# A change to a kernel

A Trainium2 kernel in raw Bass. Each change is traced through the code before it is run; then its result is given, and at the end why.

## The inputs

From the reference program:

~~~python
kernel_name = 'mk_vit_tower_postln_d2_tok_img768_r4_66b065'
~~~

The reference program's inputs, by name, type and shape:

~~~text
x: float32 [32, 3, 84, 84]
L0_tok_conv_w: float32 [192, 3, 16, 16]
L0_tok_conv_b: float32 [192]
L0_tok_pos_table: float32 [1024, 192]
L0_attn_Wq: float32 [192, 48]
L0_attn_Wkv: float32 [192, 384]
L0_attn_Wproj: float32 [192, 192]
L0_attn_bproj: float32 [192]
L0_ffn_Wg: float32 [192, 8]
L0_ffn_W1: float32 [8, 192, 768]
L0_ffn_b1: float32 [8, 768]
L0_ffn_W2: float32 [8, 768, 192]
L0_ffn_b2: float32 [8, 192]
L1_attn_Wq: float32 [192, 384]
L1_attn_Wk: float32 [192, 384]
L1_attn_Wv: float32 [192, 192]
L1_attn_lambda_p: float32 [12, 1, 1]
L1_attn_Wo: float32 [192, 192]
L1_attn_bo: float32 [192]
L1_ffn_Wg: float32 [8, 192]
L1_ffn_bg: float32 [8]
L1_ffn_Wqkv: float32 [576, 192]
L1_ffn_bqkv: float32 [576]
L1_ffn_Wproj: float32 [192, 192]
L1_ffn_bproj: float32 [192]
L1_ffn_A: float32 [8, 16, 192]
L1_ffn_ba: float32 [8, 16]
L1_ffn_Bm: float32 [8, 576, 16]
L1_ffn_bb: float32 [8, 576]
~~~

## The kernel

This version passes the check below. Parts that the changes do not touch are left out, as marked.

~~~python
from contextlib import ExitStack
import concourse.bass as bass
# ... lines 3 to 8 stand in the diff
AX = mybir.AxisListType
B, CIN, IMG, PATCH = 32, 3, 84, 16
SIDE = 32
NB = IMG // PATCH
N = NB * NB
T = B * N
C = 192
CA, CB = 128, C - 128
KP = CIN * PATCH * PATCH
KCH = KP // 128
TT = (T + 127) // 128
TP = TT * 128
PAIRS = (TT + 1) // 2
IG = 4
G = B // IG
GT = IG * N
HALF = T // 2
EPS = 1e-5
E, HID = 8, 768
HC = HID // 128
TOPK = 2
PICKS = TOPK * TT
NBLK = (TOPK * T - E) // 128 + E
NDYN = NBLK - E
THR = (T - 1) // 128
WBUF, XBUF, YBUF = 4, 4, 3
# ... lines 35 to 39 left out
KV = 2 * 128 + C
H1, D1 = 12, 16
HQ = 4
# ... lines 43 to 50 stand in the diff
       ("wqkv", 3 * C), ("wg2", E), ("wbm", 3 * C), ("wp2", C)]
W1B = [("wq1", 2 * C), ("wk1", 2 * C), ("wv1", C), ("wo1", C), ("wg2", E), ("wa2", 128), ("wqkv", 3 * C), ("wp2", C)]
def rows(t):
    return min(128, T - 128 * t)
def view(ap, dims):
    return bass.AP(tensor=ap.tensor, offset=ap.offset, ap=[list(ap.ap[0])] + [list(d) for d in dims])
def build(nc, io):
    with ExitStack() as ctx:
        def sb(name, shape, dt=F32, scope=ctx):
            return scope.enter_context(nc.sbuf_tensor(name, shape, dt))
        def sem(name):
            return ctx.enter_context(nc.semaphore(name))
        ps = ctx.enter_context(nc.psum_tensor("ps", [128, 8, 512], F32))
        consts = sb("consts", [128, sum(w for _, w in CONSTS)])
        w0a, w0b = (sb(n, [r, sum(w for _, w in cols)]) for n, r, cols in (("w0a", 128, W0A), ("w0b", CB + 1, W0B)))
        w1a, w1b = (sb(n, [r, sum(w for _, w in cols)]) for n, r, cols in (("w1a", 128, W1A), ("w1b", 104, W1B)))
        def col(pack, cols, name, r0=0, r1=None):
            at = 0
            for n, width in cols:
                if n == name:
                    return pack[r0:r1 if r1 else pack.shape[0], at:at + width]
                at += width
            raise KeyError(name)
        ident = col(consts, CONSTS, "ident")
        head_mask1 = col(consts, CONSTS, "mask1")
# ... lines 76 to 89 stand in the diff
        wo1a, wo1b = col(w1a, W1A, "wo1"), col(w1b, W1B, "wo1", 0, CB + 1)
        lam_raw = col(w1a, W1A, "lam")
        wg2b = col(w1b, W1B, "wg2", 0, CB + 1)
# ... lines 93 to 101 left out
        x_tok = sb("x_tok", [128, TT, C])
        h_tok = sb("h_tok", [128, TT, C])
# ... lines 104 to 107 left out
        xa = sb("xa", [CA, TP])
        xb = sb("xb", [CB + 1, TP])
        xpa = sb("xpa", [CA, 32 * B])
        xpb = sb("xpb", [104, 32 * B])
        gate_w = sb("gate_w", [128, 8, G, E])
# ... lines 113 to 131 left out
        with ExitStack() as moe:
            sb("below_wqk", [128, 2624], scope=moe)
            wqk_hi = sb("wqk_hi", [128, 4 * C], F32R, scope=moe)
            wqk_lo = sb("wqk_lo", [128, 4 * C], F32R, scope=moe)
            wqk_tail = sb("wqk_tail", [128, 4 * C], F32R, scope=moe)
# ... lines 137 to 145 left out
        ffn = ExitStack()
        w1t = sb("w1t", [128, WBUF, WCOLS], scope=ffn)
        w1u = sb("w1u", [TAILR, WBUF, HID], scope=ffn)
        with ExitStack() as first:
            pat = sb("pat", [128, KCH, T + C], scope=first)
# ... lines 151 to 174 stand in the diff
        hid = sb("hid", [128, 2, HID], scope=ffn)
        ys = sb("ys", [128, YBUF, C], scope=ffn)
        y2 = sb("y2", [128, TT, TOPK, C], scope=ffn)
# ... lines 178 to 186 left out
        wlate_in = sem("wlate_in")
        moec_in = sem("moec_in")
# ... lines 189 to 191 left out
        scattered = [sem(f"scattered{b}") for b in range(YBUF)]
        y2_in = [sem(f"y2_in{p}") for p in range(PAIRS)]
# ... lines 194 to 198 left out
        xT_ready = sem("xT_ready")
        xa_done, xb_done = sem("xa_done"), sem("xb_done")
# ... lines 201 to 209 left out
        summed = sem("summed")
        veps_ready, rstd_ready = sem("veps_ready"), sem("rstd_ready")
        x_ready = sem("x_ready")
        dve_chain = sem("dve_chain")
        x_cast, x_split, x_twice = sem("x_cast"), sem("x_split"), sem("x_twice")
        logits_ready, logits_read = sem("logits_ready"), sem("logits_read")
        shift_ready, gexp_ready, gates_ready = sem("shift_ready"), sem("gexp_ready"), sem("gates_ready")
        gT_ready, gT_done = sem("gT_ready"), sem("gT_done")
        gT_dve = sem("gT_dve")
# ... lines 219 to 225 stand in the diff
        y2_half = sem("y2_half")
        wqk_cast, wqk_split = sem("wqk_cast"), sem("wqk_split")
# ... lines 228 to 232 left out
        o1_ready, o1_done = sem("o1_ready"), sem("o1_done")
        ce_ready, ha_ready, ha_done, hw_done = sem("ce_ready"), sem("ha_ready"), sem("ha_done"), sem("hw_done")
# ... lines 235 to 240 stand in the diff
            whole = 512 // N
            cut = 512 - whole * N
            if j == 0:
                return [(view(dst[:, 0:1], [[32, whole], [1, N]]), view(src[:, 0:1], [[N, whole], [1, N]])),
                        (dst[:, 32 * whole:32 * whole + cut], src[:, whole * N:512])]
            rest = N - cut
            return [(dst[:, 32 * whole + cut:32 * whole + N], src[:, 0:rest]),
                    (view(dst[:, 32 * (whole + 1):32 * (whole + 1) + 1], [[32, B - whole - 1], [1, N]]),
                     view(src[:, rest:rest + 1], [[N, B - whole - 1], [1, N]]))]
# ... lines 250 to 258 left out
        XT_BANK, Y_BANK = [4, 5], [6, 7]
# ... lines 260 to 287 left out
        def _(sp):
            def load(dst, src, s):
                sp.dma_start(dst, src).then_inc(s, 16)
                return 16
# ... lines 292 to 308 left out
            for p in range(PAIRS):
                t0, t1 = 2 * p, min(2 * p + 2, TT)
                sp.wait_ge(x_ready, t1)
# ... lines 312 to 316 left out
            for j in range(E, NBLK):
                e = sp.value_load(blk_expert[0:1, j - E:j - E + 1], min_val=0, max_val=E - 1)
                load_block(j, e)
# ... lines 320 to 329 stand in the diff
            sp.wait_ge(out_sent, 16 * TT)
        @block.gpsimd
        def _(pool):
# ... lines 333 to 348 left out
            def rsqrt(layer):
                for pair in range(PAIRS):
                    ts = slice(2 * pair, min(2 * pair + 2, TT))
                    pool.wait_ge(veps_ready, PAIRS * layer + pair + 1)
                    pool.tensor_tensor(rstd[:, ts], veps[:, ts], neg_half[:, ts], ALU.pow).then_inc(rstd_ready, 1)
                    pool.wait_ge(rstd_ready, PAIRS * layer + pair + 1)
# ... lines 355 to 357 left out
            fill(v_bd[:, :, :, :], 0.0, vbd_zero)
            fill(p1[:, :, :, :, N:32], 0.0, vbd_zero)
# ... lines 360 to 370 stand in the diff
                    pool.wait_ge(xs_turned, j - XBUF + 1)
                pool.indirect_dma_start(xs[:, b, :], None, io["x_rows"], bass.IndirectOffsetOnAxis(from_row[:, j:j + 1], 0)).then_inc(gathered[b], 16)
            def scatter(j):
                b = j % YBUF
                pool.wait_ge(ys_done, j + 1)
                pool.indirect_dma_start(io["y_rows"], bass.IndirectOffsetOnAxis(to_row[:, j:j + 1], 0), ys[:, b, :], None).then_inc(scattered[b], 16)
            pool.wait_ge(rows_out, 16 * PAIRS)
            pool.wait_ge(from_ready, 1)
            for j in range(XBUF):
                gather(j)
            pool.wait_ge(to_ready, 1)
            for j in range(NBLK):
# ... lines 383 to 392 stand in the diff
            rsqrt(3)
        PREP = 11
# ... lines 395 to 398 left out
        def _(pe):
            def keep_busy(bank, n, width=128):
# ... lines 401 to 407 stand in the diff
                    if layer and t % 2 == 0:
                        keep_busy(spare[t // 2], 2)
                    if layer:
                        pe.wait_ge(x_ready, (layer - 1) * TT + t + 1)
                    else:
                        pe.wait_ge([x0_dve, x0_act][(t // 2) % 2], t // 4 + 1)
                    pe.transpose(ps[:, first + t // 4, at:at + n], x_tok[0:n, t, 0:CA], ident[0:n, 0:n])
                    pe.transpose(ps[0:CB, first + 2 + t // 4, at:at + n], x_tok[0:n, t, CA:C], ident[0:n, 0:n]).then_inc(xT_ready, 1)
# ... lines 416 to 425 left out
            for t in range(TT):
                pe.matmul(tok_bank(0, t), sel[:, 128 * t:128 * t + rows(t)], posb,
                          start=False, stop=True, skip_group_check=True).then_inc(conv_done, 1)
# ... lines 429 to 484 left out
            for t in range(TT):
# ... lines 486 to 490 left out
                    pe.wait_ge(o0_dve, 2)
                n = rows(t)
# ... lines 493 to 508 stand in the diff
                    pe.matmul(out, w_hi, x_hi[:, tok], start=True, stop=False)
                    pe.matmul(out, w_hi, x_lo[:, tok], start=False, stop=False)
                    pe.matmul(out, w_lo, x_hi[:, tok], start=False, stop=False)
                    pe.matmul(out, w_tail, xt_hi[:, tok], start=False, stop=False)
# ... lines 513 to 545 stand in the diff
                bank = XT_BANK[j % 2]
                pe.transpose(ps[:, bank, 0:128], xs[:, j % XBUF, 0:CA], ident)
                pe.transpose(ps[0:CB, bank, 128:256], xs[:, j % XBUF, CA:C], ident).then_inc(xs_turned, 1)
# ... lines 549 to 560 left out
            def block_out(j):
# ... lines 562 to 569 stand in the diff
                    mm = pe.matmul(ps[:, Y_BANK[use % 2], 0:C], hid[:, j % 2, 128 * k:128 * k + 128], w1t[:, b, HID + C * k:HID + C * k + C],
                                   start=(k == 0), stop=(k == HC - 1))
                mm.then_inc(y_ready, 1)
            def bias_out(p, use):
                pe.wait_ge(*Y_ENDS[use - 2])
# ... lines 575 to 581 left out
            for j in range(NBLK):
                if j + 2 < NBLK:
                    turn_rows(j + 2)
                if j + 1 < NBLK:
                    block_in(j + 1)
# ... lines 587 to 592 stand in the diff
                        mm = pe.matmul(ps[:, 4 + g // 2, 256 * (g % 2):256 * (g % 2) + C], padded(x, g), w,
                                       start=(start and n == 0 and g % 2 == 0), stop=(stop and n == len(terms) - 1), skip_group_check=True)
# ... lines 595 to 601 left out
            def attention(call, slots, wa, wb):
# ... lines 603 to 634 left out
                def project(t):
                    pe.wait_ge(o1_done, G * call + last_group(t) + 1)
                    if t >= 4 and t % 2 == 0:
                        pe.wait_ge(summed, PAIRS * (2 + call) + t // 2 - 1)
                    cols = slice(128 * t, 128 * t + rows(t))
                    out = ps[0:rows(t), PROJ_BANKS[t // 2], (t % 2) * C:(t % 2) * C + C]
                    pe.matmul(out, oa[:, cols], wa, start=True, stop=False)
                    pe.matmul(out, ob[:, cols], wb, start=False, stop=True).then_inc(proj_ready, 1)
# ... lines 643 to 656 left out
                for t in range(TT):
                    if last_group(t) + 4 > G + 2:
# ... lines 659 to 666 stand in the diff
            values(range(G), [(xpa, wv1a), (xpb[0:CB], wv1b)], True, True).then_inc(v_ready, 1)
            pe.wait_ge(wqk_split, 2)
            pe.wait_ge(x_split, 2)
            pe.wait_ge(x_twice, 1)
            for n_job, (kind, stack) in enumerate(QK_ORDER):
                at = (2 * C if kind == "k" else 0) + 128 * stack
                cols = slice(at, at + 128)
                if n_job >= 2:
                    pe.wait_ge(qk_act, n_job - 1)
                    pe.wait_ge(qk_dve, n_job - 1)
# ... lines 677 to 684 stand in the diff
            for g in range(G):
                pe.matmul(at_group(g, 0, C + E), padded(xpa, g), wvg2a, start=(g % 2 == 0), stop=False, skip_group_check=True)
                mm = pe.matmul(at_group(g, C, C + E), padded(xpb[0:CB + 1], g), wg2b, start=False, stop=True, skip_group_check=True)
            mm.then_inc(logits_ready, 1)
# ... lines 689 to 692 left out
            def first_term(n_job):
                c0, m = jobs[n_job]
                query_or_key(n_job, m, [(wqkva[:, c0:c0 + m], xpa)], True, False)
            def second_term(n_job):
                c0, m = jobs[n_job]
                query_or_key(n_job, m, [(wqkvb[:, c0:c0 + m], xpb)], False, False)
            def last_term(n_job):
                c0, m = jobs[n_job]
                query_or_key(n_job, m, [(wbm[:, c0:c0 + m], hwT)], False, True).then_inc(qk_ready, 1)
# ... lines 702 to 726 left out
        def _(act):
            def copy(out, in_):
# ... lines 729 to 739 stand in the diff
            act.wait_ge(conv_done, 4)
            copy(x_tok[:, 2:4, :], ps[:, 1, 0:2 * C]).then_inc(x0_act, 1)
            act.wait_ge(conv_done, 7)
            copy(x_tok[0:rows(6), 6, :], ps[0:rows(6), 3, 0:C]).then_inc(x0_act, 1)
            act.wait_ge(pool_set, PREP)
            channels_out(0, 4)
            for g in range(0, G, 2):
                act.wait_ge(kv_ready, g + 1)
                copy(k0[:, g, :], ps[:, g % 4, 0:256])
                for i in range(IG):
                    quad = slice(32 * i, 32 * i + 32)
                    ins = copy(v0[quad, g, i, :], ps[quad, g % 4, 256:KV])
                ins.then_inc(kv_act, 1)
            act.wait_ge(q0_ready, 2)
            for quad in (0, 2):
                ins = copy(*queries_out(quad))
            ins.then_inc(q0_act, 1)
            def a0T_out(r):
                act.wait_ge(a0T_ready, r + 1)
                copy(a0T[:, 4 * r:4 * r + 4, :], ps[:, 4 + r % 2, :]).then_inc(a0T_done, 1)
            for r in range(4):
                act.wait_ge(s0_ready, r + 1)
                for h in (2, 3):
                    ins = copy(*heads_out(h, r))
                ins.then_inc(s0_act, 1)
# ... lines 765 to 768 left out
            for half in range(2):
                act.wait_ge(o0_ready, half + 1)
                for out, in_ in reorder(2, half) + reorder(3, half):
                    ins = copy(out, in_)
                ins.then_inc(o0_act, 1)
# ... lines 774 to 780 stand in the diff
            gate_exp(0, TT)
            act.wait_ge(wlate_in, 32)
            copy(wqk_hi[:, :], wqk1a).then_inc(wqk_cast, 1)
            copy(wqk_tail[0:CB, :], wqk1b).then_inc(wqk_cast, 1)
            act.wait_ge(gT_ready, 1)
            copy(gatesT[:, 0:512], ps[0:E, 0, 0:512])
            copy(gatesT[:, 512:T], ps[0:E, 1, 0:T - 512]).then_inc(gT_done, 1)
            for j in range(NBLK):
# ... lines 789 to 791 left out
                z = view(ps[:, z_bank(j), 0:1], [[1, HID]])
                act.activation(hid[:, j % 2, :], z, ACT.Relu).then_inc(hid_done, 1)
# ... lines 794 to 800 stand in the diff
                    act.wait_ge(v_ready, call + 1)
# ... lines 802 to 807 left out
                for n_job, (kind, stack, m) in enumerate(kinds):
# ... lines 809 to 814 left out
                    if kind == "q":
                        copy(qT[0:m, stack, HALF:T], src).then_inc(qk_act, 1)
# ... lines 817 to 840 left out
            for n in range(2):
                act.wait_ge(ha_ready, n + 1)
                copy(adapted(n), ps[:, 2 + n, 0:HALF].rearrange("p (b n) -> p b n", n=N)).then_inc(ha_done, 1)
            act.wait_ge(gT_ready, 2)
            copy(xpb[96:104, 0:512], ps[0:E, 2, :]).then_inc(gT_done, 1)
            attention(1, [("q", 0, 128), ("k", 0, 128), ("kq", 1, 64)], 12)
        @block.vector
        def _(dve):
            links = [0]
            def link(ins):
                links[0] += 1
                ins.then_inc(dve_chain, 1)
                dve.wait_ge(dve_chain, links[0])
            def over(ap, n):
                return bass.AP(tensor=ap.tensor, offset=ap.offset, ap=[list(d) for d in ap.ap] + [[0, n]])
            dve.wait_ge(conv_done, 2)
            dve.tensor_copy(x_tok[:, 0:2, :], ps[:, 0, 0:2 * C]).then_inc(x0_dve, 1)
            dve.wait_ge(conv_done, 6)
# ... lines 859 to 865 stand in the diff
                        ins = dve.tensor_copy(out, in_)
                    ins.then_inc(xb_done, 1)
            dve.wait_ge(pool_set, PREP)
            channels_out(0, 4)
            for g in range(1, G, 2):
                dve.wait_ge(kv_ready, g + 1)
                dve.tensor_copy(k0[:, g, :], ps[:, g % 4, 0:256])
                for i in range(IG):
                    quad = slice(32 * i, 32 * i + 32)
                    ins = dve.tensor_copy(v0[quad, g, i, :], ps[quad, g % 4, 256:KV])
                ins.then_inc(kv_dve, 1)
            dve.wait_ge(q0_ready, 2)
            for quad in (1, 3):
                ins = dve.tensor_copy(*queries_out(quad))
            ins.then_inc(q0_dve, 1)
            def shift0(r):
                dve.wait_ge(s0_ready, r + 1)
                for h in (0, 1):
                    ins = dve.tensor_copy(*heads_out(h, r))
                ins.then_inc(s0_dve, 1)
# ... lines 886 to 904 left out
            def split_w1(e):
                dve.wait_ge(w1_cast, 2 * (e + 1))
                j = e % 2
                dve.tensor_tensor(w1_lo[:, j, :], w1_raw[:, 0, :], w1_hi[:, j, :].bitcast(F32), ALU.subtract).then_inc(w1_split, 1)
                low = w1_tail[CB:128, j, :]
                dve.tensor_tensor(low, w1_raw[CB:128, 1, :], low.bitcast(F32), ALU.subtract).then_inc(w1_split, 1)
            def split_w2(e):
                dve.wait_ge(w2_cast, 2 * (e + 1))
                j = e % 2
                dve.tensor_tensor(w2_lo[:, j], w2_raw[:, :, 0:CA], w2_hi[:, j].bitcast(F32), ALU.subtract).then_inc(w2_split, 1)
                dve.tensor_tensor(w2_tail[:, j, :, CB:2 * CB], w2_raw[:, :, CA:C], w2_tail[:, j, :, 0:CB].bitcast(F32), ALU.subtract).then_inc(w2_split, 1)
            for half in range(2):
                dve.wait_ge(o0_ready, half + 1)
                for out, in_ in reorder(0, half) + reorder(1, half):
                    ins = dve.tensor_copy(out, in_)
                ins.then_inc(o0_dve, 1)
            def stats_of(layer, pair, first, res):
# ... lines 922 to 931 stand in the diff
                                      res[0:n, t0:t1, :], ALU.add).then_inc(summed, 1)
                dve.wait_ge(summed, PAIRS * layer + pair + 1)
                for t in range(t0, t1):
                    ins = dve.bn_stats(stats[0:n, t, :], h_tok[0:n, t, :])
                link(ins)
                for t in range(t0, t1):
                    ins = dve.bn_aggr(mv[0:n, t, :], stats[0:n, t, :])
                link(ins)
                dve.tensor_scalar(veps[:, t0:t1], mv[:, t0:t1, 1], EPS, None, ALU.add).then_inc(veps_ready, 1)
            def normalized(layer, pair):
                dve.wait_ge(rstd_ready, PAIRS * layer + pair + 1)
                for t in range(2 * pair, min(2 * pair + 2, TT)):
                    n = rows(t)
                    dve.tensor_scalar(x_tok[0:n, t, :], h_tok[0:n, t, :], mv[0:n, t, 0:1], rstd[0:n, t:t + 1],
                                      ALU.subtract, ALU.mult).then_inc(x_ready, 1)
            def layernorm(layer, banks, res):
                for pair in range(PAIRS):
                    stats_of(layer, pair, banks[pair], res)
                    if pair >= 1:
# ... lines 951 to 960 stand in the diff
                S = lambda k: gate_s[:, k, 0:tiles]
                grid = view(iota8[:, 0:1], [[0, tiles], [1, E]])
                dve.wait_ge(logits_ready, n + 1)
                dve.tensor_copy(W(0), src).then_inc(logits_read, 1)
                dve.wait_ge(logits_read, n + 1)
                link(dve.tensor_reduce(S(0), W(0), AX.X, ALU.max))
                dve.tensor_tensor(W(1), W(0), over(S(0), E), ALU.subtract).then_inc(shift_ready, 1)
                for pick in range(2):
                    src, top, hot = W(0) if pick == 0 else W(5), S(pick), W(3 + pick)
                    if pick:
                        link(dve.scalar_tensor_tensor(W(5), W(3), -3.0e38, W(0), ALU.mult, ALU.add))
                        link(dve.tensor_reduce(S(1), W(5), AX.X, ALU.max))
                    link(dve.tensor_tensor(W(6), src, over(top, E), ALU.is_equal))
                    link(dve.tensor_tensor(W(7), W(6), grid, ALU.mult))
# ... lines 975 to 995 stand in the diff
            link(dve.tensor_tensor(places[:, 1], rank, places[:, 0], ALU.add))
            link(dve.tensor_tensor(picked[:, :, :, :], hot, view(places[:, 1, 0, 0:1], [[0, TOPK], [1, TT * E]]).rearrange("p k (t e) -> p k t e", e=E), ALU.mult))
            link(dve.tensor_reduce(pick_at[:, 0, :].rearrange("p (k t) -> p k t", k=TOPK), picked[:, :, :, :], AX.X, ALU.add))
# ... lines 999 to 1023 stand in the diff
                wait(dve, z_ready, j - 1)
# ... lines 1025 to 1029 left out
            for j in range(NBLK):
                if j + 2 < NBLK:
                    turned(j + 2)
                use = y_uses(j)
# ... lines 1034 to 1040 stand in the diff
                    n = rows(t0)
                    dve.wait_ge(y_ready, use + 2)
                    dve.tensor_tensor(x_tok[0:n, t0:t1, :], ps[0:n, Y_BANK[(use + 1) % 2], 0:(t1 - t0) * C].rearrange("p (t c) -> p t c", c=C),
# ... lines 1044 to 1050 stand in the diff
            dve.tensor_tensor(dense(x_lo[:, :]), unpadded(xpa), dense(x_hi[:, :].bitcast(F32)), ALU.subtract).then_inc(x_split, 1)
            dve.wait_ge(lam_ready, 1)
# ... lines 1053 to 1055 left out
            def attention(call, kinds, two_sets):
                def values_out():
                    dve.wait_ge(v_ready, call + 1)
                    for i in (0, 1):
                        for h in range(HQ):
                            src = view(ps[32 * i:32 * i + 32, 4, 16 * h:16 * h + 1], [[256, G], [64, 3], [1, 16]])
                            dst = view(v_bd[32 * h:32 * h + 32, i, 0, 16 * h:16 * h + 1], [[IG * C, G], [64, 3], [1, 16]])
                            ins = dve.tensor_copy(dst, src)
                    ins.then_inc(v_dve, 1)
# ... lines 1065 to 1134 left out
def kernel(**inputs):
# ... lines 1136 to 1142 left out
    row = np.arange(128)
    at = np.arange(NB) * SIDE // NB
# ... lines 1145 to 1186 left out
    everywhere = lambda v: [(0, np.broadcast_to(np.asarray(v, np.float32).reshape(1, -1), (128, np.size(v))))]
    e_of, blk = np.arange(E), np.arange(NBLK)
    first_id = np.concatenate([T * k + 128 * np.arange(TT) for k in range(TOPK)])
# ... lines 1190 to 1198 stand in the diff
    wt = np.concatenate([w1[:, :CA], w2.reshape(E, HC, 128, C).transpose(0, 2, 1, 3).reshape(E, 128, HC * C)], axis=2)
    wu = np.concatenate([w1[:, CA:], a["L0_ffn_b1"][:, None], np.zeros((E, TAILR - CB - 1, HID), np.float32)], axis=1)
    sel = np.concatenate([np.arange(N)[:, None] == tok[None, :] % N, np.ones((1, T), bool)]).astype(np.float32)
# ... lines 1202 to 1211 left out
    io, feed = {}, {}
    for name, v in arrays.items():
        feed[f"in_{name}"] = np.ascontiguousarray(v)
        io[name] = nc.dram_tensor(f"in_{name}", v.shape, F32, kind="ExternalInput").ap()
    io["x_rows"] = nc.dram_tensor("x_rows", (T, C), F32).ap()
    io["y_rows"] = nc.dram_tensor("y_rows", (TOPK * T + 128 * NBLK, C), F32).ap()
    io["out"] = nc.dram_tensor("out", (T, C), F32, kind="ExternalOutput").ap()
# ... lines 1219 to 1221 left out
~~~

## The check

Each version is built for the chip and then run in the instruction-level simulator with its race detector on. The run must end, and the outputs must be finite and agree with the reference within bounds. A version can fail by a data race, a semaphore race, a deadlock, NaN or inf, wrong values, a read of memory that it has not written, or a refusal by the build. The simulator fills memory that was never written with NaN and refuses most reads of bytes that still belong to an earlier tile.

## Change 1, to the kernel above

~~~diff
--- before.py
+++ after.py
@@ -3,6 +3,7 @@
 from concourse import mybir
 F32 = mybir.dt.float32
 F32R = mybir.dt.float32r
+BF16 = mybir.dt.bfloat16
 I32 = mybir.dt.int32
 ALU = mybir.AluOpType
 ACT = mybir.ActivationFunctionType
@@ -43,8 +44,9 @@
 R = 16
 ADAPT = 2.0
 CONSTS = [("ident", 128), ("mask1", HQ), ("expert_rows", 128), ("iota8", E)]
-MOEC = [("tri", 128), ("every", 128), ("iota128", 128), ("thr", THR), ("before", (E + 1) * E * THR), ("over", E),
-        ("iota_blk", NBLK), ("ids", 2 * PICKS), ("spare_row", NBLK)]
+MOEC = [("tri", 128), ("every", 128), ("iota128", 128), ("ids", 3 * PICKS), ("thr", THR), ("before", (E + 1) * E), ("over", E),
+        ("iota_blk", NBLK), ("spare_row", NBLK)]
+EXACT = 3 * 128 + 3 * PICKS
 W0A = [("wkv0", KV), ("wq0", 128), ("wp0", 2 * C), ("wg0", E)]
 W0B = [("wkv0", KV), ("wq0", 128), ("bp0", C), ("wg0", E), ("b2", C)]
 W1A = [("wq1", 2 * C), ("wk1", 2 * C), ("wv1", C), ("wo1", C), ("lam", H1), ("wa2", 128),
@@ -76,14 +78,15 @@
         expert_rows = col(consts, CONSTS, "expert_rows", 96, 104)
         iota8 = col(consts, CONSTS, "iota8")
         moec = sb("moec", [128, sum(w for _, w in MOEC)])
-        tri, every, iota128 = (col(moec, MOEC, n) for n in ("tri", "every", "iota128"))
+        moec_h = sb("moec_h", [128, EXACT], BF16)
+        tri, every, iota128, ids = (col(moec_h, MOEC[:4], n) for n in ("tri", "every", "iota128", "ids"))
         thresholds, before, over_base = (col(moec, MOEC, n) for n in ("thr", "before", "over"))
-        iota_blk, ids, spare_row = (col(moec, MOEC, n) for n in ("iota_blk", "ids", "spare_row"))
+        iota_blk, spare_row = (col(moec, MOEC, n) for n in ("iota_blk", "spare_row"))
         wkv0a, wkv0b = col(w0a, W0A, "wkv0"), col(w0b, W0B, "wkv0", 0, CB)
         wq0a, wq0b = col(w0a, W0A, "wq0"), col(w0b, W0B, "wq0", 0, CB)
         wp0 = col(w0a, W0A, "wp0").rearrange("p (s c) -> p s c", s=2)
         bp0 = col(w0b, W0B, "bp0", CB, CB + 1)
-        wg0a, wg0b = col(w0a, W0A, "wg0"), col(w0b, W0B, "wg0", 0, CB)
+        wg0a, wg0b = col(w0a, W0A, "wg0"), col(w0b, W0B, "wg0")
         b2r = col(w0b, W0B, "b2", 0, E)
         wqk1a, wqk1b = w1a[:, 0:4 * C], w1b[0:CB, 0:4 * C]
         wv1a, wv1b = col(w1a, W1A, "wv1"), col(w1b, W1B, "wv1", 0, CB)
@@ -151,24 +154,27 @@
             pos_sel = sb("pos_sel", [N + 1, C + T], scope=first)
             posb, sel = pos_sel[:, 0:C], pos_sel[:, C:]
         over_cmp = sb("over_cmp", [128, E * THR], scope=ffn)
-        over_part = sb("over_part", [128, E + 1, E * THR], scope=ffn)
+        over_count = sb("over_count", [128, E], scope=ffn)
+        over_part = sb("over_part", [128, E + 1, E], scope=ffn)
         over_at = sb("over_at", [128, E + 1], scope=ffn)
         over_to = sb("over_to", [128, E], scope=ffn)
         places = sb("places", [128, 2, TT, E], scope=ffn)
         picked = sb("picked", [128, TOPK, TT, E], scope=ffn)
         pick_at = sb("pick_at", [128, 2, PICKS], scope=ffn)
-        slots = sb("slots", [128, 3, PICKS], I32, scope=ffn)
-        in_row = sb("in_row", [128, PICKS, 128], F32R, scope=ffn)
-        in_blk = sb("in_blk", [128, PICKS, NBLK], scope=ffn)
-        blk_ids = sb("blk_ids", [128, PICKS, NBLK, 2], F32R, scope=ffn)
-        blk_gate = sb("blk_gate", [128, PICKS, NBLK], scope=ffn)
+        pick_mask = sb("pick_mask", [128, TT, E], BF16, scope=ffn)
+        slots = sb("slots", [128, 2, PICKS], I32, scope=ffn)
+        slot_row = sb("slot_row", [128, PICKS], BF16, scope=ffn)
+        in_row = sb("in_row", [128, PICKS, 128], BF16, scope=ffn)
+        in_blk = sb("in_blk", [128, PICKS, NBLK], BF16, scope=ffn)
+        blk_ids = sb("blk_ids", [128, PICKS, NBLK, 3], BF16, scope=ffn)
+        found = sb("found", [128, NBLK, 3], scope=ffn)
+        from_at = sb("from_at", [128, NBLK], scope=ffn)
         blk_cmp = sb("blk_cmp", [128, NDYN, E], scope=ffn)
         blk_sum = sb("blk_sum", [128, NDYN], scope=ffn)
         blk_expert = sb("blk_expert", [128, NDYN], I32, scope=ffn)
         unused = sb("unused", [128, NBLK], scope=ffn)
         from_row = sb("from_row", [128, NBLK], I32, scope=ffn)
         to_row = sb("to_row", [128, NBLK], I32, scope=ffn)
-        slot_gate = sb("slot_gate", [128, NBLK], scope=ffn)
         xs = sb("xs", [128, XBUF, C], scope=ffn)
         xga = sb("xga", [CA, 2, 128], scope=ffn)
         xgb = sb("xgb", [CB + 1, 2, 128], scope=ffn)
@@ -219,7 +225,7 @@
         picks_ready, ranks_ready = sem("picks_ready"), sem("ranks_ready")
         onehot_ready, ids_ready = sem("onehot_ready"), sem("ids_ready")
         from_ready, to_ready, expert_ready = sem("from_ready"), sem("to_ready"), sem("expert_ready")
-        blk_gate_ready, slot_gate_ready, slot_gate_done = sem("blk_gate_ready"), sem("slot_gate_ready"), sem("slot_gate_done")
+        moec_cast, x_turned, xab_done = sem("moec_cast"), sem("x_turned"), sem("xab_done")
         xs_turned, xg_done = sem("xs_turned"), sem("xg_done")
         z_ready, hid_done = sem("z_ready"), sem("hid_done")
         y_ready, ys_done, b2_done = sem("y_ready"), sem("ys_done"), sem("b2_done")
@@ -235,6 +241,8 @@
         def wait(eng, s, value):
             if not isinstance(value, int) or value > 0:
                 eng.wait_ge(s, value)
+        X_BANK = [6, 7, 0, 1]
+        TURN = {0: 0, 2: 1, 3: 2}
         def tok_bank(first, t):
             return ps[0:rows(t), first + t // 2, (t % 2) * C:(t % 2) * C + C]
         def spread(dst, src, j):
@@ -320,10 +328,11 @@
             for b in range(YBUF):
                 sp.wait_ge(scattered[b], 16 * len(range(b, NBLK, YBUF)))
             for p in range(PAIRS):
-                for t in range(2 * p, min(2 * p + 2, TT)):
-                    for k in range(TOPK):
-                        r0 = T * k + 128 * t
-                        load(y2[0:rows(t), t, k, :], io["y_rows"][r0:r0 + rows(t), :], y2_in[p])
+                t0, t1 = 2 * p, min(2 * p + 2, TT)
+                n = rows(t0)
+                for k in range(TOPK):
+                    r0 = T * k + 128 * t0
+                    load(y2[0:n, t0:t1, k, :], io["y_rows"][r0:r0 + n * (t1 - t0), :].rearrange("(t p) c -> p t c", p=n), y2_in[p])
             for t in range(TT):
                 sp.wait_ge(x_ready, 3 * TT + t + 1)
                 load(io["out"][128 * t:128 * t + rows(t), :], x_tok[0:rows(t), t, :], out_sent)
@@ -360,11 +369,12 @@
             fill(ob[CB:CB + 1, :], 1.0, vbd_zero)
             fill(hwT[:, :], 0.0, vbd_zero)
             fill(lam[:, :, :, :], 1.0, vbd_zero)
-            pool.wait_ge(wqk_cast, 2)
-            pool.tensor_tensor(wqk_lo[:, :], wqk1a, wqk_hi[:, :].bitcast(F32), ALU.subtract).then_inc(wqk_split, 1)
-            pool.wait_ge(wqk_split, 1)
-            pool.tensor_tensor(wqk_tail[CB:128, :], wqk1b, wqk_tail[0:CB, :].bitcast(F32), ALU.subtract).then_inc(wqk_split, 1)
-            pool.wait_ge(wqk_split, 2)
+            def split_wqk():
+                pool.wait_ge(wqk_cast, 2)
+                pool.tensor_tensor(wqk_lo[:, :], wqk1a, wqk_hi[:, :].bitcast(F32), ALU.subtract).then_inc(wqk_split, 1)
+                pool.wait_ge(wqk_split, 1)
+                pool.tensor_tensor(wqk_tail[CB:128, :], wqk1b, wqk_tail[0:CB, :].bitcast(F32), ALU.subtract).then_inc(wqk_split, 1)
+                pool.wait_ge(wqk_split, 2)
             def gather(j):
                 b = j % XBUF
                 if j >= XBUF:
@@ -383,10 +393,12 @@
                 if j + XBUF < NBLK:
                     gather(j + XBUF)
                 scatter(j)
+                if j == 3:
+                    split_wqk()
             pool.wait_ge(y_ready, y_uses(NBLK - 1) + 1)
             fill(qT[:, :, T:T + 8], 0.0, vbd_zero)
             rsqrt(1)
-            pool.wait_ge(xb_done, 6)
+            pool.wait_ge(xb_done, 4)
             pool.tensor_copy(dense(xt_hi[CB:128, :]), unpadded(xpb[0:CB, :])).then_inc(x_twice, 1)
             pool.wait_ge(x_twice, 1)
             rsqrt(2)
@@ -401,7 +413,7 @@
                 for _ in range(n):
                     pe.matmul(ps[:, bank, 0:width], ident, w1a[:, 0:width] if width > 128 else ident, start=True, stop=True)
             def to_channels(layer, first):
-                spare = {0: None, 1: [7] * 4, 2: [3, 3, 3, 0], 3: [4] * 4}[layer]
+                spare = {0: None, 2: [3, 3, 3, 0], 3: [4] * 4}[layer]
                 for t in range(TT):
                     n = rows(t)
                     at = 128 * (t % 4)
@@ -493,16 +505,29 @@
                 for s in range(2):
                     pe.matmul(tok_bank(2, t), view(o0[:, 256 * t + s:256 * t + s + 1], [[2, n]]), wp0[:, s, :], start=(s == 0), stop=False)
                 pe.matmul(tok_bank(2, t), xb[CB:CB + 1, 0:n], bp0, start=False, stop=True).then_inc(proj_ready, 1)
-            to_channels(1, 0)
-            pe.wait_ge(summed, 4)
-            for t in range(TT):
-                if t in (0, 4):
-                    pe.wait_ge(xa_done, 3 if t == 0 else 4)
-                    pe.wait_ge(xb_done, 3 if t == 0 else 4)
-                cols = slice(128 * t, 128 * t + 128)
-                pe.matmul(ps[:, 4, E * t:E * t + E], xa[:, cols], wg0a, start=True, stop=False)
-                mm = pe.matmul(ps[:, 4, E * t:E * t + E], xb[0:CB, cols], wg0b, start=False, stop=True)
-            mm.then_inc(logits_ready, 1)
+            def turn_pair(p):
+                if p == 0:
+                    keep_busy(2, 2)
+                for t in range(2 * p, min(2 * p + 2, TT)):
+                    n, at = rows(t), 128 * (t % 2)
+                    pe.wait_ge(x_ready, t + 1)
+                    pe.transpose(ps[:, X_BANK[p], at:at + n], x_tok[0:n, t, 0:CA], ident[0:n, 0:n])
+                    mm = pe.transpose(ps[:, X_BANK[p], 256 + at:256 + at + n], x_tok[0:n, t, CB:C], ident[0:n, 0:n])
+                mm.then_inc(x_turned, 1)
+                keep_busy(3, 2)
+            def logits(p):
+                pe.wait_ge(xab_done, p + 1)
+                for t in range(2 * p, min(2 * p + 2, TT)):
+                    cols = slice(128 * t, 128 * t + 128)
+                    pe.matmul(ps[:, 2, E * t:E * t + E], xa[:, cols], wg0a, start=True, stop=False)
+                    mm = pe.matmul(ps[:, 2, E * t:E * t + E], xb[:, cols], wg0b, start=False, stop=True)
+                return mm
+            pe.wait_ge(summed, 2)
+            for p in range(PAIRS):
+                turn_pair(p)
+                if p >= 1:
+                    logits(p - 1)
+            logits(PAIRS - 1).then_inc(logits_ready, 1)
             def split_product(banks, w_hi, w_lo, w_tail):
                 halves = [(ps[:, banks + n, 0:HALF], slice(n * HALF, (n + 1) * HALF)) for n in range(2)]
                 for out, tok in halves:
@@ -513,33 +538,29 @@
                 for out, tok in halves:
                     mm = pe.matmul(out, w_tail[0:CB], xt_lo[:, tok], start=False, stop=True)
                 return mm
-            pe.wait_ge(moec_in, 16)
+            keep_busy(3, 3, 384)
+            pe.wait_ge(moec_cast, 1)
             pe.wait_ge(picks_ready, 1)
-            M = lambda t, n: gate_w[0:n, 6, t, :]
-            pe.matmul(ps[:, 5, 0:E * (TT - 1)], tri, gate_w[:, 6, 0:TT - 1, :], start=True, stop=False, skip_group_check=True)
+            for t in range(TT - 1):
+                pe.matmul(ps[:, 5, E * (t + 1):E * (TT + 1)].rearrange("p (t e) -> p t e", e=E), every, view(pick_mask[:, t, :], [[0, TT - t], [1, E]]),
+                          start=(t == 0), stop=False, skip_group_check=True)
+            pe.matmul(ps[:, 5, 0:E * (TT - 1)], tri, pick_mask[:, 0:TT - 1, :], start=False, stop=False, skip_group_check=True)
             n = rows(TT - 1)
-            pe.matmul(ps[:, 5, E * (TT - 1):E * TT], tri[0:n, :], M(TT - 1, n), start=False, stop=False, skip_group_check=True)
-            for t in range(TT):
-                n = rows(t)
-                left = TT - t
-                mm = pe.matmul(ps[:, 5, E * (t + 1):E * (TT + 1)].rearrange("p (t e) -> p t e", e=E), every[0:n, :], view(M(t, n), [[0, left], [1, E]]),
-                               start=False, stop=(t == TT - 1), skip_group_check=True)
-            mm.then_inc(ranks_ready, 1)
+            pe.matmul(ps[:, 5, E * (TT - 1):E * TT], tri[0:n, :], pick_mask[0:n, TT - 1, :], start=False, stop=False, skip_group_check=True)
+            pe.matmul(ps[:, 5, E * TT:E * (TT + 1)], every[0:n, :], pick_mask[0:n, TT - 1, :], start=False, stop=True, skip_group_check=True).then_inc(ranks_ready, 1)
             pe.wait_ge(gates_ready, 1)
             for t in range(TT):
                 n = rows(t)
                 mm = pe.transpose(ps[0:E, t // 4, 128 * (t % 4):128 * (t % 4) + n], gates[0:n, t, :], ident[0:n, 0:n])
             mm.then_inc(gT_ready, 1)
-            pe.wait_ge(onehot_ready, 1)
+            keep_busy(3, 5, 384)
             for i in range(PICKS):
+                if i % TT == 0:
+                    pe.wait_ge(onehot_ready, i // TT + 1)
                 n = rows(i % TT)
-                mm = pe.matmul(ps[:, 6, 0:2 * NBLK], in_row[0:n, i, :], blk_ids[0:n, i, :, :].rearrange("p b v -> p (b v)"), start=(i == 0), stop=(i == PICKS - 1))
+                mm = pe.matmul(ps[:, 6, 0:3 * NBLK], in_row[0:n, i, :], blk_ids[0:n, i, :, :].rearrange("p b v -> p (b v)"), start=(i == 0), stop=(i == PICKS - 1))
             mm.then_inc(ids_ready, 1)
-            pe.wait_ge(blk_gate_ready, 1)
-            for i in range(PICKS):
-                n = rows(i % TT)
-                mm = pe.matmul(ps[:, 7, 0:NBLK], in_row[0:n, i, :].bitcast(F32), blk_gate[0:n, i, :], start=(i == 0), stop=(i == PICKS - 1))
-            mm.then_inc(slot_gate_ready, 1)
+            keep_busy(3, 4, 384)
             def turn_rows(j):
                 pe.wait_ge(gathered[j % XBUF], 16 * (j // XBUF + 1))
                 wait(pe, xg_done, 2 * (j - 1))
@@ -562,8 +583,7 @@
                 b, use = j % WBUF, y_uses(j)
                 pe.wait_ge(hid_done, j + 1)
                 if j == 0:
-                    pe.wait_ge(to_ready, 1)
-                    pe.wait_ge(slot_gate_done, 1)
+                    pe.wait_ge(from_ready, 1)
                 if use >= 2:
                     pe.wait_ge(*Y_ENDS[use - 2])
                 for k in range(HC):
@@ -587,6 +607,7 @@
                 block_out(j)
                 if j in B2_AFTER:
                     bias_out(B2_AFTER[j], y_uses(j) + 1)
+            keep_busy(2, 10, 384)
             def values(gs, terms, start, stop):
                 for g in gs:
                     for n, (x, w) in enumerate(terms):
@@ -659,8 +680,8 @@
                         project(t)
             QK_JOBS = [6, 9]
             to_channels(2, 4)
-            pe.wait_ge(xa_done, 6)
-            pe.wait_ge(xb_done, 6)
+            pe.wait_ge(xa_done, 4)
+            pe.wait_ge(xb_done, 4)
             pe.wait_ge(summed, 8)
             pe.wait_ge(wlate_in, 32)
             pe.wait_ge(vbd_zero, 7)
@@ -677,8 +698,8 @@
                 split_product(2 * (n_job % 2), wqk_hi[:, cols], wqk_lo[:, cols], wqk_tail[:, cols]).then_inc(qk_ready, 1)
             attention(0, [(0, 0, 0, 0), (1, 0, 64, 0), (0, 1, 0, 1), (1, 1, 64, 1), (0, 2, 0, 2), (1, 2, 64, 2)], wo1a, wo1b)
             to_channels(3, 0)
-            pe.wait_ge(xa_done, 8)
-            pe.wait_ge(xb_done, 8)
+            pe.wait_ge(xa_done, 6)
+            pe.wait_ge(xb_done, 6)
             pe.wait_ge(summed, 12)
             def at_group(g, c0, c1):
                 return ps[:, 4 + g // 2, 256 * (g % 2) + c0:256 * (g % 2) + c1]
@@ -729,11 +750,8 @@
                 return act.activation(out, in_, ACT.Copy)
             def channels_out(layer, first):
                 for j in range(2):
-                    act.wait_ge(xT_ready, layer * TT + (4 if j == 0 else TT))
-                    n = 512 if j == 0 else T - 512
-                    outs = spread(xpa, ps[:, first + j, :], j) if layer != 1 else []
-                    if layer == 1:
-                        outs.append((xa[:, 512 * j:512 * j + n], ps[:, first + j, 0:n]))
+                    act.wait_ge(xT_ready, TURN[layer] * TT + (4 if j == 0 else TT))
+                    outs = spread(xpa, ps[:, first + j, :], j)
                     for out, in_ in outs:
                         ins = copy(out, in_)
                     ins.then_inc(xa_done, 1)
@@ -774,7 +792,13 @@
                 if half == 0:
                     a0T_out(2)
                     a0T_out(3)
-            channels_out(1, 0)
+            act.wait_ge(moec_in, 16)
+            copy(moec_h[:, :], moec[:, 0:EXACT]).then_inc(moec_cast, 1)
+            for p in range(PAIRS):
+                c0, n = 256 * p, min(256, T - 256 * p)
+                act.wait_ge(x_turned, p + 1)
+                copy(xa[:, c0:c0 + n], ps[:, X_BANK[p], 0:n])
+                copy(xb[0:CB, c0:c0 + n], ps[CB:128, X_BANK[p], 256:256 + n]).then_inc(xab_done, 1)
             def gate_exp(n, tiles):
                 act.wait_ge(shift_ready, n + 1)
                 act.activation(gate_w[:, 2, 0:tiles], gate_w[:, 1, 0:tiles], ACT.Exp).then_inc(gexp_ready, 1)
@@ -794,7 +818,7 @@
             act.wait_ge(wlate_in, 32)
             act.activation(lam_exp[:, :], lam_raw[:, :], ACT.Exp).then_inc(lam_ready, 1)
             channels_out(2, 4)
-            act.wait_ge(xa_done, 6)
+            act.wait_ge(xa_done, 4)
             copy(dense(x_hi[:, :]), unpadded(xpa)).then_inc(x_cast, 1)
             def attention(call, kinds, exps):
                 def values_out():
@@ -859,7 +883,7 @@
             dve.tensor_copy(x_tok[:, 4:6, :], ps[:, 2, 0:2 * C]).then_inc(x0_dve, 1)
             def channels_out(layer, first):
                 for j in range(2):
-                    dve.wait_ge(xT_ready, layer * TT + (4 if j == 0 else TT))
+                    dve.wait_ge(xT_ready, TURN[layer] * TT + (4 if j == 0 else TT))
                     n = 512 if j == 0 else T - 512
                     outs = spread(xpb[0:CB], ps[0:CB, first + 2 + j, :], j)
                     for out, in_ in outs:
@@ -922,10 +946,14 @@
                 t0, t1 = 2 * pair, min(2 * pair + 2, TT)
                 n = rows(t0)
                 if layer == 1:
-                    dve.wait_ge(y2_in[pair], 32 * (t1 - t0))
-                    dve.tensor_tensor(h_tok[0:n, t0:t1, :], res[0:n, t0:t1, :], y2[0:n, t0:t1, 0, :], ALU.add).then_inc(y2_half, 1)
+                    dve.wait_ge(y2_in[pair], 16 * TOPK)
+                    for t in range(t0, t1):
+                        ins = dve.scalar_tensor_tensor(h_tok[0:n, t, :], y2[0:n, t, 0, :], pick_at[0:n, 1, t:t + 1], res[0:n, t, :], ALU.mult, ALU.add)
+                    ins.then_inc(y2_half, 1)
                     dve.wait_ge(y2_half, pair + 1)
-                    dve.tensor_tensor(h_tok[0:n, t0:t1, :], h_tok[0:n, t0:t1, :], y2[0:n, t0:t1, 1, :], ALU.add).then_inc(summed, 1)
+                    for t in range(t0, t1):
+                        ins = dve.scalar_tensor_tensor(h_tok[0:n, t, :], y2[0:n, t, 1, :], pick_at[0:n, 1, TT + t:TT + t + 1], h_tok[0:n, t, :], ALU.mult, ALU.add)
+                    ins.then_inc(summed, 1)
                 else:
                     dve.wait_ge(proj_ready, (layer - (layer > 1)) * TT + t1)
                     dve.tensor_tensor(h_tok[0:n, t0:t1, :], ps[0:n, first, 0:(t1 - t0) * C].rearrange("p (t c) -> p t c", c=C),
@@ -951,10 +979,6 @@
                         normalized(layer, pair - 1)
                 normalized(layer, PAIRS - 1)
             layernorm(0, [2, 3, 4, 5], x_tok)
-            halves = [slice(0, 512), slice(512, T)]
-            for j, cols in enumerate(halves):
-                dve.wait_ge(xT_ready, TT + (4 if j == 0 else TT))
-                dve.tensor_copy(xb[0:CB, cols], ps[0:CB, 2 + j, 0:cols.stop - cols.start]).then_inc(xb_done, 1)
             def gating(n, factor, src):
                 tiles = src.ap[-2][1] if len(src.ap) == 3 else src.ap[1][1] * src.ap[2][1]
                 W = lambda k: gate_w[:, k, 0:tiles, :]
@@ -975,21 +999,21 @@
                     link(dve.tensor_reduce(S(2 + pick), W(7), AX.X, ALU.min))
                     link(dve.tensor_tensor(hot, grid, over(S(2 + pick), E), ALU.is_equal))
                 if n == 0:
-                    dve.tensor_tensor(W(6), W(3), W(4), ALU.add).then_inc(picks_ready, 1)
-                else:
-                    link(dve.tensor_tensor(W(6), W(3), W(4), ALU.add))
+                    dve.tensor_tensor(pick_mask[:, :, :], W(3), W(4), ALU.add).then_inc(picks_ready, 1)
+                link(dve.tensor_tensor(W(6), W(3), W(4), ALU.add))
                 dve.wait_ge(gexp_ready, n + 1)
                 link(dve.tensor_reduce(S(4), W(2), AX.X, ALU.add))
                 link(dve.reciprocal(S(5), S(4)))
                 link(dve.tensor_tensor(W(7), W(2), over(S(5), E), ALU.mult))
                 dve.scalar_tensor_tensor(gates[:, 0:tiles, :], W(7), factor, W(6), ALU.mult, ALU.mult).then_inc(gates_ready, 1)
-            gating(0, 1.0, ps[:, 4, 0:TT * E].rearrange("p (t e) -> p t e", e=E))
+            gating(0, 1.0, ps[:, 2, 0:TT * E].rearrange("p (t e) -> p t e", e=E))
             dve.wait_ge(ranks_ready, 1)
             rank = ps[:, 5, 0:TT * E].rearrange("p (t e) -> p t e", e=E)
             totals = ps[:, 5, TT * E:(TT + 1) * E]
             hot = gate_w[:, 3:5, 0:TT, :]
             link(dve.tensor_tensor(over_cmp[:, :].rearrange("p (e m) -> p e m", m=THR), over(totals, THR), view(thresholds, [[0, E], [1, THR]]), ALU.is_gt))
-            link(dve.tensor_tensor(over_part[:, :, :], view(over_cmp[:, :], [[0, E + 1], [1, E * THR]]), before.rearrange("p (i n) -> p i n", i=E + 1), ALU.mult))
+            link(dve.tensor_reduce(over_count[:, :], over_cmp[:, :].rearrange("p (e m) -> p e m", m=THR), AX.X, ALU.add))
+            link(dve.tensor_tensor(over_part[:, :, :], view(over_count[:, :], [[0, E + 1], [1, E]]), before.rearrange("p (i n) -> p i n", i=E + 1), ALU.mult))
             link(dve.tensor_reduce(over_at[:, :], over_part[:, :, :], AX.X, ALU.add))
             link(dve.scalar_tensor_tensor(over_to[:, :], over_at[:, 0:E], 128.0, over_base, ALU.mult, ALU.add))
             link(dve.scalar_tensor_tensor(places[:, 0], rank, 128.0, view(over_to[:, :], [[0, TT], [1, E]]), ALU.is_ge, ALU.mult))
@@ -999,25 +1023,25 @@
             first_e = gate_s[:, 2:4, 0:TT]
             link(dve.scalar_tensor_tensor(slots[:, 0, :].rearrange("p (k t) -> p k t", k=TOPK), first_e, 128.0,
                                           pick_at[:, 0, :].rearrange("p (k t) -> p k t", k=TOPK), ALU.mult, ALU.add))
-            dve.tensor_scalar(slots[:, 1, :], slots[:, 0, :], 127, None, ALU.bitwise_and)
-            link(dve.tensor_scalar(slots[:, 2, :], slots[:, 0, :], 7, None, ALU.arith_shift_right))
-            link(dve.tensor_tensor(in_blk[:, :, :], over(slots[:, 2, :], NBLK), view(iota_blk, [[0, PICKS], [1, NBLK]]), ALU.is_equal))
-            dve.tensor_tensor(blk_ids[:, :, :, :], over(in_blk[:, :, :], 2), view(ids, [[2, PICKS], [0, NBLK], [1, 2]]), ALU.mult)
-            dve.tensor_tensor(in_row[:, :, :], over(slots[:, 1, :], 128), view(iota128, [[0, PICKS], [1, 128]]), ALU.is_equal).then_inc(onehot_ready, 1)
+            link(dve.tensor_scalar(slots[:, 1, :], slots[:, 0, :], 7, None, ALU.arith_shift_right))
+            link(dve.scalar_tensor_tensor(slot_row[:, :], slots[:, 1, :], -128.0, slots[:, 0, :], ALU.mult, ALU.add))
+            link(dve.tensor_tensor(in_blk[:, :, :], over(slots[:, 1, :], NBLK), view(iota_blk, [[0, PICKS], [1, NBLK]]), ALU.is_equal))
+            dve.tensor_tensor(blk_ids[:, :, :, :], over(in_blk[:, :, :], 3), view(ids, [[3, PICKS], [0, NBLK], [1, 3]]), ALU.mult)
+            for k in range(TOPK):
+                part = slice(TT * k, TT * k + TT)
+                dve.tensor_tensor(in_row[:, part, :], over(slot_row[:, part], 128), view(iota128, [[0, TT], [1, 128]]), ALU.is_equal).then_inc(onehot_ready, 1)
             link(dve.tensor_tensor(picked[:, :, :, :], hot, view(gates[:, 0, 0:1], [[0, TOPK], [1, TT * E]]).rearrange("p k (t e) -> p k t e", e=E), ALU.mult))
-            link(dve.tensor_reduce(pick_at[:, 1, :].rearrange("p (k t) -> p k t", k=TOPK), picked[:, :, :, :], AX.X, ALU.add))
-            dve.tensor_tensor(blk_gate[:, :, :], in_blk[:, :, :], over(pick_at[:, 1, :], NBLK), ALU.mult).then_inc(blk_gate_ready, 1)
+            dve.tensor_reduce(pick_at[:, 1, :].rearrange("p (k t) -> p k t", k=TOPK), picked[:, :, :, :], AX.X, ALU.add)
             dve.wait_ge(ids_ready, 1)
-            found = ps[:, 6, 0:2 * NBLK].rearrange("p (b v) -> p b v", v=2)
-            dve.tensor_copy(from_row[:, :], found[:, :, 0]).then_inc(from_ready, 1)
-            link(dve.scalar_tensor_tensor(unused[:, :], found[:, :, 1], 0.0, spare_row, ALU.is_equal, ALU.mult))
-            dve.scalar_tensor_tensor(to_row[:, :], unused[:, :], -1.0, found[:, :, 1], ALU.add, ALU.add).then_inc(to_ready, 1)
+            link(dve.tensor_copy(found[:, :, :], ps[:, 6, 0:3 * NBLK].rearrange("p (b v) -> p b v", v=3)))
+            link(dve.scalar_tensor_tensor(from_at[:, :], found[:, :, 0], -1.0, found[:, :, 1], ALU.add, ALU.add))
+            dve.tensor_scalar(from_row[:, :], from_at[:, :], 0.0, None, ALU.max).then_inc(from_ready, 1)
+            link(dve.scalar_tensor_tensor(unused[:, :], found[:, :, 0], 0.0, spare_row, ALU.is_equal, ALU.mult))
+            link(dve.tensor_tensor(unused[:, :], unused[:, :], found[:, :, 0], ALU.add))
+            dve.scalar_tensor_tensor(to_row[:, :], unused[:, :], -1.0, found[:, :, 2], ALU.add, ALU.add).then_inc(to_ready, 1)
             link(dve.tensor_tensor(blk_cmp[:, :, :], view(over_at[:, 1:E + 1], [[0, NDYN], [1, E]]), over(iota_blk[:, E:NBLK], E), ALU.is_le))
             link(dve.tensor_reduce(blk_sum[:, :], blk_cmp[:, :, :], AX.X, ALU.add))
             dve.tensor_scalar(blk_expert[:, :], blk_sum[:, :], float(E - 1), None, ALU.min).then_inc(expert_ready, 1)
-            dve.wait_ge(slot_gate_ready, 1)
-            dve.tensor_copy(slot_gate[:, :], ps[:, 7, 0:NBLK]).then_inc(slot_gate_done, 1)
-            dve.wait_ge(slot_gate_done, 1)
             dve.wait_ge(vbd_zero, 1)
             def turned(j):
                 dve.wait_ge(xs_turned, j + 1)
@@ -1034,7 +1058,7 @@
                 dve.wait_ge(y_ready, use + 1)
                 if j >= YBUF:
                     dve.wait_ge(scattered[j % YBUF], 16 * (j // YBUF))
-                dve.tensor_scalar(ys[:, j % YBUF, :], ps[:, Y_BANK[use % 2], 0:C], slot_gate[:, j:j + 1], None, ALU.mult).then_inc(ys_done, 1)
+                dve.tensor_copy(ys[:, j % YBUF, :], ps[:, Y_BANK[use % 2], 0:C]).then_inc(ys_done, 1)
                 if j in B2_AFTER:
                     p = B2_AFTER[j]
                     t0, t1 = 2 * p, min(2 * p + 2, TT)
@@ -1044,7 +1068,7 @@
                                       x_tok[0:n, t0:t1, :], ALU.add).then_inc(b2_done, 1)
             layernorm(1, [0, 1, 2, 3], x_tok)
             channels_out(2, 4)
-            dve.wait_ge(xb_done, 6)
+            dve.wait_ge(xb_done, 4)
             link(dve.tensor_copy(dense(xt_hi[0:CB, :]), unpadded(xpb[0:CB, :])))
             dve.tensor_tensor(dense(xt_lo[:, :]), unpadded(xpb[0:CB, :]), dense(xt_hi[0:CB, :].bitcast(F32)), ALU.subtract).then_inc(x_split, 1)
             dve.wait_ge(x_cast, 1)
@@ -1190,9 +1214,10 @@
     moec = {
         "tri": [(0, row[:, None] < row[None, :])], "every": [(0, np.ones((128, 128)))],
         "iota128": everywhere(row), "thr": everywhere(128 * np.arange(1, THR + 1)),
-        "before": everywhere(np.broadcast_to(e_of[None, :, None] < np.arange(E + 1)[:, None, None], (E + 1, E, THR))),
+        "before": everywhere(e_of[None, :] < np.arange(E + 1)[:, None]),
         "over": everywhere(128 * (E - 1 - e_of)), "iota_blk": everywhere(blk - E),
-        "ids": [(0, np.stack([row[:, None] + first_id % T, row[:, None] + first_id + 1], axis=-1).reshape(128, -1))],
+        "ids": [(0, np.stack([np.broadcast_to(row[:, None] + 1, (128, PICKS)), np.broadcast_to(first_id % T, (128, PICKS)),
+                              np.broadcast_to(first_id, (128, PICKS))], axis=-1).reshape(128, -1))],
         "spare_row": [(0, TOPK * T + 1 + 128 * blk[None, :] + row[:, None])],
     }
     w1, w2 = a["L0_ffn_W1"], a["L0_ffn_W2"]
~~~

### Trace

1. Hunks in order.
   - BF16 is imported. MOEC is reordered, `ids` grows to 3*PICKS, `before` shrinks, and EXACT appears.
   - `moec_h` is added, and `wg0b` gains row CB.
   - ffn buffers are resized or added: `over_count`, `pick_mask`, `slot_row`, `found`, `from_at`. `blk_gate` and `slot_gate` go.
   - Semaphores `moec_cast`, `x_turned`, `xab_done` replace the slot-gate ones. X_BANK and TURN appear.
   - SP: one y2 load per pair and pick.
   - Pool: `split_wqk` moves to after `scatter(3)`, and the `xb_done` count drops.
   - PE: `turn_pair`/`logits` replace `to_channels(1, 0)`. Rank and id matmuls are bf16, and fillers are added.
   - ACT: casts moec, evacuates xa/xb.
   - DVE: gate applied at the y2 sum, routing arithmetic changed.
   - Host: new `before` and `ids`.

2. Constants: N=25, T=800, TT=7, rows(6)=32, PAIRS=4, E=8, THR=6, PICKS=14, NBLK=20, NDYN=12. EXACT = 384+42 = 426, exactly tri, every, iota128, ids in the new MOEC order, so `col(moec_h, MOEC[:4], n)` and `moec[:, 0:EXACT]` agree. Space shrinks: `in_row` falls from 7168 to 3584 bytes, `before` loses 1440, and `moec_h` adds 852.

3. Does bf16 lose an integer? `row+1` reaches 128, iota128 reaches 127, `first_id % T` is 128t. For k=1, `first_id` is 800+128t = 32(25+4t), at most 32*49. All fit eight significant bits. The masks are 0 or 1, and products with them are exact. PSUM sums in fp32. The reductions all write fp32 buffers.

4. Semaphore counts. `xT_ready` now rises only in layers 0, 2 and 3, and TURN maps these to 0, 1 and 2: layer 2 waits for 11 and 14, layer 3 for 18 and 21. `xa_done` and `xb_done` reach 2, 4, 6, and the changed waits ask for 4 and 6. `turn_pair` waits `x_ready` 1..7, which layernorm 0 supplies.

5. Transposes. For p=0, bank 6 takes columns 0, 128 and 256, 384. `x_tok[..., CB:C]` is 128 channels, 64..191, so channels 128..191 sit on partitions 64..127, and ACT copies `ps[CB:128]` to `xb[0:CB]`. For p=3, n=32 and columns 768..799 are written. The logits read up to 896, as the removed loop did, so columns 800..895 rest on a fill that is left out. Row CB of `xb` beyond column 128 and row CB of `wg0b` also rest on lines left out.

6. PSUM reuse. `pe.wait_ge(summed, 2)` means DVE has read pairs 0 and 1 in banks 2 and 3, where the fillers and logits write. Banks 4 and 5 stay with layernorm 0 until `summed` 4, which `x_ready` 7 implies. `logits(3)` waits `xab_done` 4, so ACT has left banks 6, 7, 0 and 1 before gT and the ids use 0, 1 and 6. `block_out(0)` now waits `from_ready`, which follows the copy of bank 6 into `found`. Within bank 2 each logits pair of matmuls closes before the next start, so cleared bits do no harm.

7. Ranks. The t=0 `every` matmul starts bank 5 on columns 8..63. As the Trainium skill on PSUM states, first_mm clears bits over the whole bank, so the later `tri` matmul overwrites columns 0..7 and adds to 8..47. Tile 6 adds 32 rows to 48..55, and the total at 56..63 gets all seven tiles. The counts match the old scheme.

8. Slot arithmetic. `iota_blk` is blk−8, so slots can be negative. The arithmetic shift floors, and `slot_row` = slot − 128*floor lies in 0..127. A used slot gives `from_at` = row+128t and `to_row` = row+first_id. An unused one gives −1, raised to 0, and 1600+128b+row, below 4160. `over_count` times e<i reproduces the former threshold sum.

9. Gate at the end. `pick_at[:, 1]` is k*TT+t, as the sum indexes it. Its reduce has no link, yet a linked copy of `found` follows, and its wait covers earlier work on the strict-FIFO VectorE long before layernorm 1. y2 pair 3 loads 32 rows with p=32, and two DMAs of 16 meet `16 * TOPK`.

10. Who orders `moec_h` for DVE? PE waits `moec_cast` before the rank matmuls, DVE waits `ranks_ready`, and only then reads ids and iota128. The fp32 `thresholds` are reached through ACT's `moec_in` wait by the same chain.

11. `split_wqk` after `scatter(3)`: ACT's casts come before its hid loop, so pool's wait on `wqk_cast` 2 cannot close a cycle. PE asks for `wqk_split` 2 only after the blocks. Gather 8 is delayed but not blocked.

12. Fillers. `keep_busy(3, 3, 384)` reads `w1a[:, 0:384]`. Which wait covers its load? ACT guards the same columns by `wlate_in` 32 after `gate_exp`. The printed PE wait on `wlate_in` comes after `to_channels(2, 4)`, later than this read. The earlier PE lines, 416–425 and 429–490, are left out. The width branch was already in the function, so a wide call exists in lines not printed, and its guard is unseen. This remains the open point: if no earlier PE wait exists, it is a race with the w1a DMA. The printed lines do not establish that.

13. Onehot: two increments, i=0 waits 1 and i=7 waits 2. `in_row` halves are written before each. `blk_ids` precedes both on the same queue.

14. Weighing. Counts, banks, exactness and addresses all close. The riskiest new access is the bank 2 and 3 reuse, closed by `pe.wait_ge(summed, 2)`. The early w1a read is the one doubt, and would be a data race. The forecast is a pass with that reservation.

Verdict before the run: it passes the check (chance of passing: 62 in 100).

### Result

The version failed with a data race.

~~~text
RaceCondition: Single-core race (core 0)
READ(w1a) without proper synchronization with prior op WRITE(w1a) that updates wlate_in to 16, but this READ only waited on wlate_in >= 0. The prior op is SDMA packets on HWDGE queue of SP (qSPDynamicHW) engines 0,1,2,3,4,5,6,7,8,9,10,11,12,13,14,15 (#19 on engine 0).
Prior Instruction I-71 :  SP DMACopy out=[dt.float32@w1a_set:[[2644, 128], [1, 2644]]] in=[dt.float32@in_w1a_set:[[2644, 128], [1, 2644]]] queue=qSPDynamicHW mode=Copy oob_is_err=True cce_op=AluOpType.bypass single_packet=False ant_dge_precooked=True  update:S[wlate_in]+=16
Current Instruction I-903 :  PE Matmult out=[dt.float32@ps_set+1536:[[4096, 128], [1, 384]]] in=[dt.float32@w1a_set:[[2644, 128], [1, 384]], dt.float32@consts_set:[[268, 128], [1, 128]]] start_tensor_calc=True stop_tensor_calc=True tile_size=(128, 128) tile_position=(0, 0) 
~~~

## Trying a fix

Step 12 found it. I-903 writes 384 columns at `ps` offset 1536, bank 3: `keep_busy(3, 3, 384)`, new here, reading `w1a`. PE has waited only for `wlate_in` >= 0; the load I-71 updates it to 16. A wait for 32 before it also covers the wide fillers at (3, 5), (3, 4) and (2, 10).

~~~diff
--- before.py
+++ after.py
@@ -539,4 +539,5 @@
                     mm = pe.matmul(out, w_tail[0:CB], xt_lo[:, tok], start=False, stop=True)
                 return mm
+            pe.wait_ge(wlate_in, 32)
             keep_busy(3, 3, 384)
             pe.wait_ge(moec_cast, 1)
~~~

ACT already waits for `wlate_in` 32 before it copies `gatesT`, so the count is reachable, and both loads sharing the semaphore must then have landed. All four changed wide fillers follow the new wait in PE order. A deadlock would need SP to hold these loads for later PE work, which is unlikely, though SP's load lines are left out. The remaining risk is a second fault in the routing, the new exact dtypes or the reused banks that this race hid. Chance of passing: 83 in 100.

The patched version passed the check.

The run confirms that the added PE wait orders all four wide fillers after the `w1a` load and closes no deadlock; the patched version was not run on a chip. The patch cures the fault and keeps every part of the change. It gives up only PE's freedom to pass this point before the load lands. The forecast's "both loads sharing the semaphore" rests on left-out SP lines.

## Why change 1 failed

The rule is in the message: a read has to be ordered after the write, for instance by a wait on the writer's semaphore or by a chain of waits through another engine that has waited on it, even when the product is thrown away. The Trainium skill on DMA likewise says that only the full completion count shows that the data has landed. Before the change, the printed filler calls used the default width, which reads `ident`, and the printed reads of `w1a` on PE came after its later `wlate_in` wait. The printed code reads no filler result.

On a chip. Only the checker objects to this; by the code and the pages no harm to the result on a chip follows (not run).

The trace in hindsight. Step 12 reached the exact place and named the race, then left it open on a weak inference: "a wide call exists in lines not printed, and its guard is unseen". The width branch in `keep_busy` proves neither an earlier wide call nor a guard at this point, because any wide call in the lines left out could sit after the later wait. The printed `to_channels` calls use width 128, which reads only `ident`.

The printed code pointed the other way. PE's one printed `pe.wait_ge(wlate_in, 32)` comes after `to_channels(2, 4)` and would be redundant if an earlier PE wait existed. ACT places `act.wait_ge(wlate_in, 32)` after `gate_exp(0, TT)`, just before its first printed use of those columns. So the printed guards belonged to later work on both engines.

Step 14 ranked the closed bank 2 and 3 reuse as riskiest and forecast a pass over a read with no printed guard. The numbers of steps 2, 7, 8 and 13 hold, and the patched version passed with one wait added.

To carry over. When a change adds a dummy or warm-up matmul, check the operand its width selects, and find what orders it after that operand's load, even though the result is thrown away: an earlier wait on the load on the same engine, or one on another engine whose later signal this engine has waited for, as DVE is ordered after the `moec` load in step 10.
